# A change to a kernel

A Trainium2 kernel in raw Bass. Each change is traced through the code before it is run; then its result is given, and at the end why.

## The inputs

The reference program's inputs, by name, type and shape:

~~~text
L0_attn_x: float32 [16, 256, 128]
L0_attn_W1: float32 [128, 128]
L0_attn_b1: float32 [128]
L0_attn_W2: float32 [128, 128]
L0_attn_b2: float32 [128]
L0_attn_Wg: float32 [3072, 128]
L0_attn_bg: float32 [3072]
L0_attn_Wo: float32 [128, 1024]
L0_attn_bo: float32 [128]
L0_ffn_keys: float32 [16, 128]
L0_ffn_w1: float32 [16, 512, 128]
L0_ffn_b1: float32 [16, 512]
L0_ffn_w2: float32 [16, 128, 512]
L0_ffn_b2: float32 [16, 128]
L0_ffn_rw: float32 [16, 128]
L0_ffn_rb: float32 [16]
L1_attn_Wq: float32 [128, 128]
L1_attn_Wk: float32 [128, 128]
L1_attn_Wv: float32 [128, 128]
L1_attn_Wo: float32 [128, 128]
L1_attn_bo: float32 [128]
L1_attn_Aq: float32 [16, 128]
L1_attn_Bq: float32 [128, 16]
L1_attn_Ak: float32 [16, 128]
L1_attn_Bk: float32 [128, 16]
L1_attn_Av: float32 [16, 128]
L1_attn_Bv: float32 [128, 16]
L1_attn_Ao: float32 [16, 128]
L1_attn_Bo: float32 [128, 16]
L1_ffn_wf: float32 [128, 128]
L1_ffn_uf: float32 [128, 128]
L1_ffn_bf: float32 [128]
L1_ffn_wi: float32 [128, 128]
L1_ffn_ui: float32 [128, 128]
L1_ffn_bi: float32 [128]
L1_ffn_wc: float32 [128, 128]
L1_ffn_uc: float32 [128, 128]
L1_ffn_bc: float32 [128]
L1_ffn_wo: float32 [128, 128]
L1_ffn_uo: float32 [128, 128]
L1_ffn_bo: float32 [128]
L1_ffn_in_c: float32 [128]
~~~

## The kernel

This version passes the check below. Parts that the changes do not touch are left out, as marked.

~~~python
import concourse.bass as bass
from concourse import mybir
from contextlib import ExitStack
DT = mybir.dt
fp32, bf16, i32, u32 = DT.float32, DT.bfloat16, DT.int32, DT.uint32
ACT = mybir.ActivationFunctionType
ALU = mybir.AluOpType
B, N, D = 16, 256, 128
TOK = B * N
TT = N // 128
H, DH = 16, 64
PAIRS = H // 2
WINDOW = 64
SCALE0 = DH ** -0.5
E, TOPK, F = 16, 4, 512
FC = F // 128
H1, DH1 = 16, 8
SCALE1 = DH1 ** -0.5
RANK, LORA = 16, 1.0 / 16
NPART = 3
MROW = 64
NMAX = NPART * H // 2
BIG = 1.0e30
EPS = 1e-5
GT = 128
# ... lines 26 to 32 stand in the diff
WCOLS = WA + WB
def batch_loop(eng, front, end, back, body):
    for b in range(front):
        body(b)
    with eng.Fori(front, end) as b:
        body(b)
    for b in range(end, end + back):
        body(b)
# ... lines 41 to 44 left out
    def before(self, b, k=0):
# ... lines 46 to 74 left out
def build(nc, t, out):
    ctx = ExitStack()
    with ctx:
        def sb(name, shape, dt=fp32, c=ctx):
            return c.enter_context(nc.sbuf_tensor(name, shape, dt))
        def sem(name):
            return ctx.enter_context(nc.semaphore(name))
        psum = ctx.enter_context(nc.psum_tensor("psum", [128, 8 * 512], fp32))
        bank = [psum[:, i * 512:(i + 1) * 512] for i in range(8)]
        ident = sb("ident", [128, 128])
        x_all = sb("x_all", [128, B * TT, D])
        wall = sb("wall", [128, E, WCOLS])
        posf_all = sb("posf_all", [128, B * TT * TOPK])
        pos_all = sb("pos_all", [128, B * TT * TOPK], u32)
        gate_all = sb("gate_all", [128, B, TT * TOPK])
        count = sb("count", [128, E])
        first_row = sb("first_row", [128, E])
# ... lines 92 to 94 left out
        delta = sb("delta", [128, E])
# ... lines 96 to 165 left out
        cw = sb("cw", [128, 4, D])
        cwqk = sb("cwqk", [128, 2, D])
        lora_a = sb("lora_a", [RANK, 4, D])
        lora_b = sb("lora_b", [RANK, 4, D])
        gw = sb("gw", [128, 4, D])
        gu = sb("gu", [128, 4, D])
        gcol = sb("gcol", [128, 4])
        bo1 = sb("bo1", [128, D])
        bo2 = sb("bo2", [128, D])
        identb = sb("identb", [128, 128], bf16)
# ... lines 176 to 180 left out
        shift = qst[0][:, :, :].rearrange("q h n -> q (h n)").bitcast(fp32).rearrange("q (n e) -> q n e", e=E)
# ... lines 182 to 184 left out
        c2 = sb("c2", [128, N])
        e2 = ExitStack()
        xg = sb("xg", [128, 4, D], c=e2)
        xgT = sb("xgT", [128, 4, GT], c=e2)
        wA = sb("wA", [128, 4, WA], c=e2)
        wB = sb("wB", [128, 4, WB], c=e2)
# ... lines 191 to 199 stand in the diff
        x2T = sb("x2T", [128, 3, N])
        parts = sb("parts", [128, NPART, 2 * N], bf16)
        rest = sb("rest", [128, 2 * N])
# ... lines 203 to 223 left out
        UP = [psum[:, 0:1024], psum[:, 1024:2048]]
# ... lines 225 to 227 left out
        ys = nc.dram_tensor("ys", (NT * GT, D), fp32, kind="Internal").ap()
# ... lines 229 to 231 left out
        names = """w_in xT_in0 xT_in1 xT_in2 xT_in3 wg_in rest_in x_in wall_in cst cst2 went_on hA_mm hA_act hB_mm h_ready
            qk_mm q_ev k_ev v_mm v_ev hv_ready
            scores shifted_ready exps rinv_ready pn_ready pn1_ready pt_mm ptA_ev ptB_ev pv_mm ot_ev wo_mm yT_ev
            m_y var_ready pow_ready x1c_ready m_x x1T_ready m_l mask_ready m_r pos_ready xsq_ready x1_kept scat exp_w top_ready
            ksq_ready rmat_ready a_done plan_ready zrow_ready plan_out plan_in pad_in
# ... lines 237 to 243 stand in the diff
        def is_pair(b, p, off):
            return 0 <= 8 * b + p + off < 8 * B if isinstance(b, int) else True
        def is_batch(b, off):
            return 0 <= b + off < B if isinstance(b, int) else True
        def need(eng, name, n):
            if not isinstance(n, int) or n > 0:
                eng.wait_ge(s[name], n)
        def need_alone(eng, name, n):
            if not isinstance(n, int) or n > 0:
                eng.wait_ge(s[name], n)
                eng.sem_inc(s["went_on"], 1)
# ... lines 255 to 259 left out
        def has(b, off):
            return 0 <= b + off < B if isinstance(b, int) else True
# ... lines 262 to 268 left out
        OB, TO, MIS = bank[5][:, 0:N], bank[5][:, N:2 * N], [bank[6], bank[7]]
# ... lines 270 to 274 left out
            need(eng, f"free{use[0]}", tally[use[0]].before(b, use[1] + done))
        def need_x2T_x3T(eng, b):
            need(eng, f"free{TX[0]}", tally[TX[0]].before(b))
# ... lines 278 to 284 stand in the diff
        block = ctx.enter_context(nc.Block())
        NCH = TOK // 512
        @block.sync
        def _(sp):
            def load(dst, src, signal):
                dst = dst[:, :, :] if len(dst.shape) == 3 else dst[:, :]
                sp.dma_start(dst, t[src]).then_inc(s[signal], 16)
            for dst, src in ((w1, "w1T"), (w2, "w2T"), (cols, "colsA")):
                load(dst, src, "w_in")
            for c in range(4):
                sp.dma_start(hT[:, c * (TOK // 4):(c + 1) * (TOK // 4)], t["xT"][:, c * (TOK // 4):(c + 1) * (TOK // 4)]).then_inc(s[f"xT_in{c}"], 16)
            load(wg, "wgT", "wg_in")
            for dst, src in ((ident, "ident"), (bv, "bvB"), (keysT, "keysT"), (rwT, "rwT"), (rconst, "rbB"), (wo, "woT")):
# ... lines 298 to 303 stand in the diff
            sp.wait_ge(s["plan_ready"], 1)
            sp.dma_start(plan_d, plan2[:, :, :].rearrange("q k c -> q (k c)")).then_inc(s["plan_out"], 16)
            sp.wait_ge(s["zrow_ready"], 1)
            for e in range(3):
                pad(sp, e)
            sp.wait_ge(s["plan_out"], 16)
            sp.dma_start(plan[:, :], plan_d.rearrange("(o t) c -> o (t c)", o=1)).then_inc(s["plan_in"], 16)
            for e in range(3, E // 2):
                pad(sp, e)
            sp.wait_ge(s["plan_in"], 16)
            sp.wait_ge(s["pad_in"], 16 * (E + 1))
            sp.wait_ge(s["a_done"], 4)
            def row_of(n):
                at = 2 * n + 1
                src = plan[0:1, at:at + 1] if isinstance(n, int) else plan[0:1, bass.ds(at, 1)]
                return sp.value_load(src, min_val=0, max_val=DUMMY)
            def load_rows(n, buf):
                need_alone(sp, "tin_mm", n - 3)
                sp.dma_start(xg[:, buf, :], xs[bass.ds(row_of(n), GT), :]).then_inc(s[f"xg_in{buf}"], 16)
            def store_rows(n, buf):
                need_alone(sp, "yrow_ready", n + 2)
                need_alone(sp, "ys_out", 8 * n)
                sp.dma_start(ys[bass.ds(n * GT, 2 * GT), :].rearrange("(a p) d -> p a d", a=2), yrow[:, buf:buf + 2, :]).then_inc(s["ys_out"], 16)
# ... lines 327 to 343 stand in the diff
                    spread_maxima(b, TMB, par, 1)
                if has(b, 2):
                    load = (par + 2) % 3
                    need_alone(sp, "parts_ready", b + 3)
                    need_alone(sp, "stk", 16 * NSTK * (b + 2))
                    for w in range(2):
                        sp.dma_start(qkd[w].rearrange("a r n -> r a n"), parts[:, :, w * N:(w + 1) * N]).then_inc(s["qkd_out"], 16)
# ... lines 351 to 354 left out
                    for qa in range(NPART):
                        count = NPART - qa
                        sp.dma_start(kst[load][DH1 * n:DH1 * (n + count), :, :], rows[1, 0:DH1 * count, :, :]).then_inc(s["stk"], 16)
                        for k in range(count):
                            sp.dma_start(qst[load][DH1 * (n + k):DH1 * (n + k + 1), :, :], rows[0, DH1 * qa:DH1 * (qa + 1), :, :]).then_inc(s["stk"], 16)
                        n += count
                    sp.dma_start(qst[load][MROW:MROW + NMAX, :, :], no_maxima).then_inc(s["stk"], 16)
                if has(b, 1):
                    spread_maxima(b, TMA, (par + 1) % 3, 0)
            def spread_maxima(b, use, slot, half):
                need_alone(sp, f"free{use[0]}", tally[use[0]].before(b, use[1] + 1))
                hh = H1 // 2
                sp.dma_start(qst[slot][MROW:MROW + NMAX, half * hh:half * hh + hh, :],
                             mrow[:, half, :].rearrange("q (o n) -> q o n", o=1).to_broadcast([NMAX, hh, N])).then_inc(s["mrow_in"], 16)
            no_maxima = zeros.bitcast(bf16).rearrange("(q h) n -> q h n", h=H1)
            sp.wait_ge(s["zeros_out"], 16 * NMAX * H1 // 128)
            sp.wait_ge(s["cleared"], 2)
            attention_loop(sp, attention)
            for c in range(B // 4):
                sp.wait_ge(s["fin_ready"], c + 1)
                sp.dma_start(out[c * 4 * N:(c + 1) * 4 * N, :].rearrange("(n p) d -> p n d", p=128), x_all[:, 8 * c:8 * c + 8, :]).then_inc(s["out_done"], 16)
            sp.wait_ge(s["out_done"], 16 * B // 4)
        @block.gpsimd
        def _(pool):
# ... lines 379 to 394 left out
            g.memset(count[:, :], 0.0).then_inc(s["cst"], 1)
# ... lines 396 to 402 left out
            def body(b):
                for p in range(8):
                    if p == 5 and is_batch(b, 1):
                        need(pool, "v_mm", 4 * b + 4)
                        g.tensor_copy(hV[:, :], hT[:, bass.ds((b + 1) * N, N)]).then_inc(s["hv_ready"], 1)
# ... lines 408 to 410 left out
                    if p == 5 and is_batch(b, -1):
                        need(pool, "x1c_ready", b)
                        g.tensor_copy(x_all[:, bass.ds((b - 1) * TT, TT), :], x1c[:, :, :]).then_inc(s["x1_kept"], 1)
                    if p < 4 and is_batch(b, -2):
                        if p == 0:
                            need_alone(pool, "pos_ready", b - 1)
                        for k in (2 * p, 2 * p + 1):
                            nc.gpsimd.indirect_dma_start(
                                out=xs, out_offset=bass.IndirectOffsetOnAxis(pos[:, k:k + 1], 0),
                                in_=x1c[:, k // TOPK, :], in_offset=None).then_inc(s["scat"], 16)
                    if is_pair(b, p, 0):
                        par = p % 2
                        for h in range(2):
                            need_alone(pool, "rinv_ready", 2 * pair(b, p) + (h + 1))
                            for it in range(TT - h):
                                n = 2 * h + it
                                x = P[:, par, it, h, 0:(N - WINDOW if it == 0 else N)]
                                g.tensor_scalar(x, x, rinv[:, par, n:n + 1], None, ALU.mult).then_inc(s["pn_ready"], 1)
            batch_loop(pool, 2, B - 1, 3, body)
            pool.wait_ge(s["scat"], 16 * B * TT * TOPK)
# ... lines 431 to 436 left out
            def select_rows():
                rows = kst[0][MROW:MROW + NMAX, :, :]
                g.drain()
                for half in range(2):
                    r = rows[:, half * H1 // 2:(half + 1) * H1 // 2, :]
                    for k in range(NPART):
                        g.affine_select(out=r, in_=r, compare_op=ALU.not_equal, fill=1.0, base=-k * H1 // 2,
                                        pattern=[[-1, H1 // 2], [0, N]], channel_multiplier=1)
                        g.drain()
            def select_copy(k):
                g.drain()
# ... lines 448 to 457 stand in the diff
                g.drain()
                w //= 2
            g.tensor_tensor(at, at, shift[:, :, 0:1], ALU.add)
            g.drain()
            g.tensor_copy(pos_all[:, :], posf_all[:, :])
# ... lines 463 to 470 left out
            g.memset(v32[:, :, :, :, DH1:DH1 + 1], 1.0).then_inc(s["cleared"], 1)
            pool.wait_ge(s["wB_ready"], NT)
            clear(2)
# ... lines 474 to 502 stand in the diff
                    g.tensor_copy(x_all[:, bass.ds((b - 1) * TT, TT), :], x3c[:, :, :]).then_inc(s["x3_kept"], 1)
                if has(b, 3):
# ... lines 505 to 513 stand in the diff
            def new_state(b):
                if has(b, -2):
                    need_alone(pool, "gate_act", b - 1)
                    g.tensor_scalar(tf[:, :], tf[:, :], 1.0, 0.5, ALU.add, ALU.mult)
                    g.tensor_scalar(ti[:, :], ti[:, :], 1.0, None, ALU.add)
                    g.drain()
                    g.tensor_tensor(c2[:, :], c2[:, :], tf[:, :], ALU.mult)
                    g.tensor_tensor(tg[:, :], tg[:, :], ti[:, :], ALU.mult)
# ... lines 522 to 540 stand in the diff
            g.tensor_tensor(xo, xo, per_batch(state), ALU.add).then_inc(s["h_pre_last"], 1)
            for c in range(GROUPS):
                if c == 1:
                    pool.wait_ge(s["h_act"], GROUPS)
                    g.tensor_tensor(xt, xt, xo, ALU.add).then_inc(s["last_sum"], 1)
                pool.wait_ge(s["var3_ready"], c + 1)
                g.tensor_tensor(rstd2[:, c, :], ve2[:, c, :], minus_half[:, :], ALU.pow).then_inc(s["pow3_ready"], 1)
        @block.tensor
        def _(pe):
            mm = nc.tensor.matmul
            pe.wait_ge(s["w_in"], 48)
            def qk(b, p, n):
# ... lines 553 to 558 left out
                mm(J[:, N:2 * N], wg[:, H * DH + r * 128:H * DH + (r + 1) * 128], tok, start=True, stop=True).then_inc(s["qk_mm"], 1)
            def vproj(nv, half, jt):
                need(pe, "v_ev", nv)
                c0 = 2 * H * DH + half * 512
                mm(M[:, :], hV[:, jt * 128:(jt + 1) * 128], wg[:, c0:c0 + 512], start=True, stop=True).then_inc(s["v_mm"], 1)
            for c in range(NCH + 1):
                if c < NCH:
# ... lines 566 to 569 left out
                    mm(bank[c % 2][:, :], w1[:, :], hT[:, c * 512:(c + 1) * 512], start=True, stop=True).then_inc(s["hA_mm"], 1)
                if c >= 1:
# ... lines 572 to 574 left out
                    mm(bank[2 + c % 2][:, :], w2[:, :], h1[:, (c - 1) % 2, :], start=True, stop=True).then_inc(s["hB_mm"], 1)
# ... lines 576 to 582 left out
            mm(M[:, 0:E], ones[:, :], ksq[:, :], start=True, stop=True).then_inc(s["ksq_ready"], 1)
# ... lines 584 to 588 left out
            def body(b):
                for p in range(8):
                    par, par1 = p % 2, (p - 1) % 2
# ... lines 592 to 655 left out
            def after_attention(b, p):
# ... lines 657 to 671 left out
                if p == 7:
# ... lines 673 to 677 left out
                    mm(M[:, E:2 * E], onesb[:, :], mask[:, 0, :], start=False, stop=True)
                    mm(M[:, 2 * E:3 * E], onesb[:, :], mask[:, 0, :], start=True, stop=False)
                    mm(M[:, 2 * E:3 * E], onesb[:, :], mask[:, 1, :], start=False, stop=True).then_inc(s["m_r"], 1)
            batch_loop(pe, 2, B - 1, 2, body)
            pe.wait_ge(s["wall_in"], 16)
# ... lines 683 to 688 stand in the diff
                need(pe, f"xg_in{buf}", loads)
# ... lines 690 to 716 stand in the diff
                        need(pe, "wB_ready", n - 1)
                        need(pe, "yrow_ready", n - 3)
# ... lines 719 to 725 stand in the diff
                nxt = (par + 1) % 3
                for p in range(8):
                    if has(b, 0):
# ... lines 729 to 736 left out
                    off, j = quad(b, p)
                    if p % 2 == 0 and has(b, off):
# ... lines 739 to 742 left out
                        for jt in range(TT):
                            for r in range(4):
                                hd = 4 * j + r
                                last = mm(OB[32 * r:32 * r + 32, 0:N], v32[:, vpar, jt, hd, :], pc[:, hd // 2 % 4, r % 2, jt, :],
                                          start=(jt == 0), stop=(jt == TT - 1))
                        last.then_inc(s["pv_full"], 1)
                    if p == 4 and has(b, -2):
# ... lines 750 to 755 stand in the diff
                    if p % 2 == 1 and has(b, off):
                        need(pe, "o_free", 4 * b + (p - 1) // 2)
                        for it in range(TT):
                            last = nc.tensor.transpose(TO[:, it * 128:(it + 1) * 128], oTc[:, it * 128:(it + 1) * 128], ident[:, :])
# ... lines 760 to 762 left out
                    if p == 1 and has(b, 2):
                        need_free(pe, b, QK)
                        need_x2T_x3T(pe, b)
                        mm(shared(QK)[:, 0:N], cwqk[:, 0, :], x2T[:, (par + 2) % 3, :], start=True, stop=True)
                        mm(shared(QK)[:, N:2 * N], cwqk[:, 1, :], x2T[:, (par + 2) % 3, :], start=True, stop=True).then_inc(s[f"full{QK[0]}"], 1)
                    if p == 2 and has(b, -1):
                        need_free(pe, b, TOT)
                        need(pe, "to_free", 4 * b)
# ... lines 771 to 777 stand in the diff
                        last.then_inc(s[f"full{VP[0]}"], 1)
                    if p == 3 and has(b, -1):
                        need_free(pe, b, WO)
# ... lines 781 to 824 left out
            pe.wait_ge(s["scan_done"], B + 1)
            for it in range(TT):
                last = mm(SB[0][:, it * D:(it + 1) * D], c2[:, it * 128:(it + 1) * 128], gu[:, 3, :], start=True, stop=True)
            last.then_inc(s["state_mm"], 1)
        @block.scalar
        def _(act):
            sc = nc.scalar
            act.wait_ge(s["w_in"], 48)
            def qk_evac(b, p, n):
                r = (p + 7) % 8
                need(act, "qk_mm", n + 1)
                sc.activation(qT[:, r, :], J[:, 0:N], ACT.Identity, bias=cols[:, 3 + r:4 + r]).then_inc(s["q_ev"], 1)
                sc.activation(kT[:, r, :], J[:, N:2 * N], ACT.Identity, bias=cols[:, 3 + PAIRS + r:4 + PAIRS + r]).then_inc(s["k_ev"], 1)
            for c in range(NCH + 1):
                if c < NCH:
# ... lines 840 to 842 left out
                    sc.activation(h1[:, c % 2, :], bank[c % 2][:, :], ACT.Silu, bias=cols[:, 0:1]).then_inc(s["hA_act"], 1)
                if c >= 1:
                    act.wait_ge(s["hB_mm"], c)
                    sc.activation(hT[:, (c - 1) * 512:c * 512], bank[2 + c % 2][:, :], ACT.Identity, bias=cols[:, 1:2]).then_inc(s["h_ready"], 1)
# ... lines 847 to 850 left out
            def body(b):
                for p in range(8):
                    par, par1 = p % 2, (p - 1) % 2
# ... lines 854 to 858 left out
                    if is_pair(b, p, -2):
                        need(act, "pt_mm", 2 * pair(b, p, -1))
                        need(act, "pv_mm", pair(b, p, -3))
                        sc.activation(PT[:, par, 1, WINDOW:2 * N], PTB[:, WINDOW:2 * N], ACT.Copy).then_inc(s["ptB_ev"], 1)
                    if is_pair(b, p, -1):
                        need(act, "rinv_ready", 2 * pair(b, p))
                        x = P[:, par1, 1, 1, :]
                        sc.activation(x, x, ACT.Identity, scale=rinv[:, par1, 3:4]).then_inc(s["pn1_ready"], 1)
                    if p == 5 and is_batch(b, -1):
                        need(act, "m_x", b)
                        sc.activation(x1T[:, :], M[:, 0:N], ACT.Copy).then_inc(s["x1T_ready"], 1)
                    if is_pair(b, p, 0):
                        need(act, "pt_mm", 2 * pair(b, p) - 2 if not isinstance(b, int) or 8 * b + p > 1 else 0)
                        for h in range(2):
                            for it in range(TT):
# ... lines 874 to 876 left out
                                last = sc.activation(P[:, par, it, h, 0:w], shifted[:, par, it, h, 0:w], ACT.Exp, scale=-1.0,
                                                     bias=least[:, par, n:n + 1], accum_out=rowsum[:, par, n:n + 1])
# ... lines 879 to 881 left out
                    if p == 5 and is_batch(b, -1):
                        for it in range(TT):
                            sc.activation(sqj[:, :], x1c[:, it, :], ACT.Square, accum_out=xsq[:, it:it + 1]).then_inc(s["xsq_ready"], 1)
                            need(act, "xsq_ready", 2 * b - 1 + it)
                    if p == 2 and is_batch(b, -1):
                        need(act, "wo_mm", 8 * b)
                        need(act, "m_y", b - 1)
                        sc.activation(yT[:, :], Y[:, 0:N], ACT.Identity, bias=cols[:, 2:3]).then_inc(s["yT_ev"], 1)
            batch_loop(act, 2, B - 1, 2, body)
            for k in range(0, E, 4):
                act.wait_ge(s["b2_mm"], k + 4)
                sc.copy(wall[:, k:k + 4, WA + FC * D:WCOLS], psum[:, k * D:(k + 4) * D].rearrange("q (e d) -> q e d", e=4))
            act.drain().then_inc(s["a_done"], 1)
            act.wait_ge(s["plan_ready"], 1)
            act.wait_ge(s["zrow_ready"], 1)
            for e in range(E // 2, E + 1):
# ... lines 898 to 912 stand in the diff
                    if has(b, 0):
                        need(act, "st_full", 8 * b + p + 1)
                        need(act, "pv_full", 4 * b + (p // 2 - 1))
                        sc.activation(pc[:, p % 4, :, :, :].rearrange("q h j n -> q (h j n)"), ST, ACT.Exp, scale=SCALE1).then_inc(s["exps1"], 1)
                    if p % 2 == 0 and has(b, off):
                        need(act, "pv_full", 4 * b + p // 2)
                        need(act, "to_full", 4 * b + (p // 2 - 1))
                        sc.activation(oTc[:, :], OB, ACT.Copy).then_inc(s["o_free"], 1)
# ... lines 921 to 927 stand in the diff
                        last.then_inc(s[f"free{VP[0]}"], 1)
                    if p == 1 and has(b, 0):
                        maxima_row(b, TMB, 1)
                    if p == 1 and has(b, 2):
                        need_full(act, b, QK)
                        need(act, "qkd_out", 32 * (b + 2))
                        sc.activation(parts[:, 0, :], shared(QK)[:, :], ACT.Copy).then_inc(s["a1_ready"], 1)
                    if p == 4 and has(b, -2):
# ... lines 936 to 947 stand in the diff
                            last = sc.activation(x2T[:, par, :], shared(TX)[:, 0:N], ACT.Copy)
# ... lines 949 to 957 stand in the diff
                    act.wait_ge(s["h_pre"], c + 1)
                else:
                    act.wait_ge(s["h_pre_last"], 1)
                sc.activation(xo_all[:, 8 * c:8 * c + 8, :], xo_all[:, 8 * c:8 * c + 8, :], ACT.Tanh).then_inc(s["h_act"], 1)
            for c in range(GROUPS):
                act.wait_ge(s["scale_ready"], c + 1)
# ... lines 964 to 966 left out
                last.then_inc(s["fin_ready"], 1)
        @block.vector
        def _(dve):
# ... lines 970 to 975 left out
            v.tensor_scalar(first_row[:, :], first_row[:, :], 16.0, None, ALU.mult).then_inc(s["rmat_ready"], 1)
# ... lines 977 to 986 left out
            def body(b):
                for p in range(8):
                    par, par1 = p % 2, (p - 1) % 2
                    if is_pair(b, p, -2):
                        need(dve, "pv_mm", pair(b, p, -3))
                        need(dve, "pt_mm", 2 * pair(b, p, -2) + 1)
                        v.tensor_copy(PT[:, par, 0, WINDOW:2 * N], PTA[:, WINDOW:2 * N]).then_inc(s["ptA_ev"], 1)
# ... lines 994 to 997 left out
                    if is_pair(b, p, 0):
                        for h, bk in ((0, S0), (1, S1)):
                            need_alone(dve, "scores", 2 * pair(b, p) + (h + 1))
                            for it in range(TT):
# ... lines 1002 to 1004 left out
                                v.tensor_tensor_reduce(out=shifted[:, par, it, h, 0:w], in0=bk[:, c0:c0 + w],
                                                       in1=band[:, it, 0:w], scale=-SCALE0, scalar=3.0e38, op0=ALU.add, op1=ALU.min,
                                                       accum_out=least[:, par, n:n + 1]).then_inc(s["shifted_ready"], 1)
# ... lines 1008 to 1065 left out
                    if p == 7:
# ... lines 1067 to 1078 left out
                        v.tensor_copy(pos[:, :], posf[:, :]).then_inc(s["pos_ready"], 1)
# ... lines 1080 to 1116 left out
            v.drain().then_inc(s["plan_ready"], 1)
            v.tensor_tensor(past[:, :], ncum[:, :], ntile[:, :], ALU.subtract)
            v.drain()
            v.scalar_tensor_tensor(past[:, :], past[:, :], float(GT), first_row[:, :], ALU.mult, ALU.subtract)
# ... lines 1121 to 1128 stand in the diff
                return dve.value_load(src, min_val=0, max_val=E - 1)
            def weights_A(e, par):
                v.tensor_copy(wA[:, par, :], wall[:, bass.ds(e, 1), 0:WA].rearrange("q o c -> q (o c)")).then_inc(s["wA_ready"], 1)
            def weights_B(e, par):
                v.tensor_copy(wB[:, par, :], wall[:, bass.ds(e, 1), WA:WCOLS].rearrange("q o c -> q (o c)")).then_inc(s["wB_ready"], 1)
            def rows_T(n, buf):
                need(dve, "tin_mm", n + 1)
                v.tensor_copy(xgT[:, buf, :], TI[buf % 2][:, 0:GT]).then_inc(s["xgT_ready"], 1)
            for n in range(2):
                first = expert_of(n)
# ... lines 1139 to 1167 stand in the diff
                        weights_A(e, q)
                        need(dve, "up_mm", 4 * n - 4)
                        rows_T(n + 2, q)
# ... lines 1171 to 1184 stand in the diff
                for h in (2 * p, 2 * p + 1):
                    need(dve, "s_full", H1 * (b + 1) + (h + 1))
                    v.tensor_reduce(out=mx[:, :, h], in_=SB[(par + 1 + h) % 3].rearrange("q (i n) -> q i n", i=TT),
                                    axis=mybir.AxisListType.X, op=ALU.max).then_inc(s["max_done"], 1)
# ... lines 1189 to 1199 left out
            def norm_tiles(b):
                first = 0 if has(b, 3) else TT
                outs = [x2c[:, it, :] for it in range(TT)] if has(b, 3) else []
                return sums[:, first:, :], outs + ([x3c[:, it, :] for it in range(TT)] if has(b, -1) else [])
            def norms_start(b):
                if has(b, 3):
                    need(dve, "comb_done", b + 4)
                if has(b, -1):
                    need_full(dve, b, WO)
                    need(dve, "x2_kept", b)
                    v.tensor_tensor(res2, shared(WO)[:, 0:N].rearrange("q (i d) -> q i d", i=TT), x_all[:, bass.ds((b - 1) * TT, TT), :], ALU.add).then_inc(s[f"free{WO[0]}"], 1)
# ... lines 1211 to 1213 left out
                moments(v, x, n, st2, mv2[:, 0], nh2[:, 0, 0:n], ve2[:, 0, 0:n]).then_inc(s["var2_ready"], 1)
# ... lines 1215 to 1230 left out
            def attention(b, par):
                for p in range(8):
# ... lines 1233 to 1236 left out
                    off, j = quad(b, p)
                    if p % 2 == 1 and has(b, off):
                        need(dve, "to_full", 4 * b + (p - 1) // 2)
                        o = TO.rearrange("q (i r c) -> q i r c", i=TT, r=4)
                        v.reciprocal(dinv[:, :, :], o[:, :, :, DH1])
                        v.drain()
                        for it in range(TT):
# ... lines 1244 to 1261 stand in the diff
            v.tensor_tensor(state[:, :, :], SB[0][:, 0:N].rearrange("q (i d) -> q i d", i=TT), bo2[:, :].rearrange("q (o d) -> q o d", o=1).to_broadcast([128, TT, D]), ALU.add)
            v.drain().then_inc(s["state_ready"], 1)
            for c in range(GROUPS - 1):
                xo, xt = group(c)
                v.tensor_tensor(xo, xo, per_batch(state), ALU.add).then_inc(s["h_pre"], 1)
            def squared(c):
                x, h = x_all[:, 8 * c:8 * c + 8, :], xo_all[:, 8 * c:8 * c + 8, :]
                if c < GROUPS - 1:
                    dve.wait_ge(s["h_act"], c + 1)
                    v.tensor_tensor(x, x, h, ALU.add)
                    v.drain()
                else:
                    dve.wait_ge(s["last_sum"], 1)
                moments(v, x, 8, st2, mv2[:, c], nh2[:, c, :], ve2[:, c, :]).then_inc(s["var3_ready"], 1)
            def scales(c):
                dve.wait_ge(s["pow3_ready"], c + 1)
                refine(v, rstd2[:, c, :], nh2[:, c, :], u2[:, :])
                v.scalar_tensor_tensor(shift2[:, c, :], mv2[:, c, :, 0], -1.0, rstd2[:, c, :], ALU.mult, ALU.mult).then_inc(s["scale_ready"], 1)
            dve.wait_ge(s["x3_kept"], B + 1)
# ... lines 1281 to 1296 left out
    for dst, src in (("w1T", "attn_W1"), ("w2T", "attn_W2"), ("wgT", "attn_Wg"), ("keysT", "ffn_keys"), ("rwT", "ffn_rw")):
# ... lines 1298 to 1331 left out
~~~

## The check

Each version is built for the chip and then run in the instruction-level simulator with its race detector on. The run must end, and the outputs must be finite and agree with the reference within bounds. A version can fail by a data race, a semaphore race, a deadlock, NaN or inf, wrong values, a read of memory that it has not written, or a refusal by the build. The simulator fills memory that was never written with NaN and refuses most reads of bytes that still belong to an earlier tile. The race detector takes semaphore waits and drains, with what follows from them, as order. Queue order serves between TensorE's matmuls and transposes, except in the row-tile case below; on another engine it does not order a compute instruction's write after an earlier compute instruction's read, whatever the distance. It also counts as data races, when nothing orders them, two engines on one PSUM bank and 32-partition quadrant, reads included; two matmuls from different row tiles of one tiling mode into one bank and quadrant; and two Pool instructions in which different Q7 cores both read or both write the same 16 partitions, the cores being counted from each operand's start partition. A wait on an engine's compute instruction covers its earlier compute instructions. Most reads of SBUF or PSUM bytes last written under another tensor's name are refused, padding included.

## Change 1, to the kernel above

~~~diff
--- before.py
+++ after.py
@@ -26,7 +26,8 @@
 CAP = TOK + GT
 DUMMY = E * CAP
 NT = (TOK * TOPK + E * (GT - 1)) // GT
-NT += -NT % 4
+TURN = 8
+NT += -NT % TURN
 ROWS = DUMMY + GT
 WA = F + FC
 WB = FC * D + D
@@ -191,9 +192,9 @@
         hid = sb("hid", [128, 4, FC, GT], c=e2)
         yrow = sb("yrow", [128, 4, D], c=e2)
         e2.close()
-        yk = sb("yk", [128, TT * TOPK, D])
-        posc = sb("posc", [128, TT * TOPK], u32)
-        gcur = sb("gcur", [128, TT * TOPK])
+        yk = sb("yk", [128, 3, TT * TOPK, D])
+        posc = sb("posc", [128, 2, TT * TOPK // 2], u32)
+        gcur = sb("gcur", [128, 3, TT * TOPK])
         sums = sb("sums", [128, 2 * TT, D])
         acc, res2 = sums[:, 0:TT, :], sums[:, TT:2 * TT, :]
         x2c = sb("x2c", [128, TT, D])
@@ -237,7 +238,7 @@
             b2_mm xg_in0 xg_in1 xg_in2 xg_in3 tin_mm xgT_ready wA_ready wB_ready up_mm hid_ready dn_mm yrow_ready ys_out
             cw_in lora_mm c_set cleared mrow_in to_full to_free st_full exps1 s_full max_done pv_full o_free full0 full1 free0 free1 a1_ready parts_ready
             qkd_out stk zeros_out nm_ready x2_ready x2_kept x3_ready x3_kept gate_act scan_done
-            yk_in comb_done var2_ready pow2_ready posc_ready state_mm state_ready h_pre h_pre_last last_sum var3_ready pow3_ready scale_ready h_act fin_ready out_done""".split()
+            yk_in0 yk_in1 gates_in weighed comb_done var2_ready pow2_ready posc_ready state_mm state_ready h_pre h_pre_last last_sum var3_ready pow3_ready scale_ready h_act fin_ready out_done""".split()
         s = {n: sem(n) for n in names}
         def pair(b, p, off=0):
             return 8 * b + (p + off)
@@ -278,7 +279,7 @@
         def quad(b, p):
             return (-1, 3) if p < 2 else (0, p // 2 - 1)
         def is_tile(i, p, off):
-            return 0 <= 4 * i + p + off < NT if isinstance(i, int) else True
+            return 0 <= TURN * i + p + off < NT if isinstance(i, int) else True
         def pad(eng, e):
             at = eng.value_load(pad_at[0:1, e:e + 1], min_val=0, max_val=DUMMY) if e < E else DUMMY
             eng.dma_start(xs[bass.ds(at, GT), :], zrow[:, :]).then_inc(s["pad_in"], 16)
@@ -298,6 +299,9 @@
                 load(dst, src, "rest_in")
             sp.dma_start(x_all[:, :, :], t["x"].rearrange("(n p) d -> p n d", p=128)).then_inc(s["x_in"], 16)
             load(wall[:, :, 0:WA + FC * D + 1], "wall", "wall_in")
+            sp.wait_ge(s["wo_mm"], PAIRS * B)
+            for dst, src in ((cw, "cw"), (lora_a, "lora_a"), (lora_b, "lora_b"), (gw, "gw"), (gu, "gu"), (gcol, "gcol"), (bo1, "bo1"), (bo2, "bo2")):
+                load(dst, src, "cw_in")
             sp.wait_ge(s["zrow_ready"], 1)
             for k in range(0, NMAX * H1, 128):
                 sp.dma_start(zeros[k:k + 128, :], zrow[:, :]).then_inc(s["zeros_out"], 16)
@@ -327,17 +331,13 @@
             for n in range(4):
                 load_rows(n, n)
             def body(i):
-                for p in range(4):
-                    n = 4 * i + p
+                for p in range(TURN):
+                    n = TURN * i + p
                     if is_tile(i, p, 4):
-                        load_rows(n + 4, p)
+                        load_rows(n + 4, p % 4)
                     if p % 2 == 1 and is_tile(i, p, -5):
                         store_rows(n - 5, (p - 5) % 4)
-                if isinstance(i, int) and i == 0:
-                    for dst, src in ((cw, "cw"), (lora_a, "lora_a"), (lora_b, "lora_b"), (gw, "gw"), (gu, "gu"), (gcol, "gcol"),
-                                     (bo1, "bo1"), (bo2, "bo2")):
-                        load(dst, src, "cw_in")
-            batch_loop(sp, 2, NT // 4 - 1, 2, body)
+            batch_loop(sp, 2, NT // TURN - 1, 2, body)
             sp.wait_ge(s["ys_out"], 8 * NT)
             def attention(b, par):
                 if has(b, 0):
@@ -448,10 +448,11 @@
                 g.tensor_copy(kst[k][MROW:MROW + NMAX, :, :].rearrange("q h n -> q (h n)").bitcast(fp32),
                               kst[0][MROW:MROW + NMAX, :, :].rearrange("q h n -> q (h n)").bitcast(fp32))
             npos = B * TT * TOPK
-            pool.wait_ge(s["plan_ready"], 3)
+            pool.wait_ge(s["plan_ready"], 2)
+            for e in range(E):
+                g.tensor_scalar(shift[:, :, e], posf_all[:, :], first_row[:, e:e + 1], delta[:, e:e + 1], ALU.is_ge, ALU.mult)
+            g.drain()
             at = posf_all[:, :].rearrange("q (n o) -> q n o", o=1)
-            g.tensor_tensor(shift[:, :, :], shift[:, :, :], delta[:, :].rearrange("q (o e) -> q o e", o=1).to_broadcast([128, npos, E]), ALU.mult)
-            g.drain()
             w = E // 2
             while w:
                 g.tensor_tensor(shift[:, :, 0:w], shift[:, :, 0:w], shift[:, :, w:2 * w], ALU.add)
@@ -474,29 +475,24 @@
             select_copy(2)
             g.drain().then_inc(s["cleared"], 1)
             pool.wait_ge(s["ys_out"], 8 * NT)
-            def fetch(b):
-                if has(b, 4):
-                    g.tensor_copy(posc[:, :], pos_all[:, bass.ds((b + 4) * TT * TOPK, TT * TOPK)]).then_inc(s["posc_ready"], 1)
-                    need_alone(pool, "posc_ready", b + 5)
-                    need_alone(pool, "comb_done", b + 4)
-                    for n in range(TT * TOPK):
-                        g.indirect_dma_start(out=yk[:, n, :], out_offset=None, in_=ys,
-                                             in_offset=bass.IndirectOffsetOnAxis(posc[:, n:n + 1], 0)).then_inc(s["yk_in"], 16)
+            def fetch(b, par, half):
+                if has(b, 5):
+                    slot, count = (par + 2) % 3, TT * TOPK // 2
+                    need_alone(pool, f"yk_in{half}", 16 * count * (b + 5))
+                    if half == 0:
+                        need_alone(pool, "comb_done", b + 3)
+                        g.tensor_copy(gcur[:, slot, :], gate_all[:, bass.ds(b + 5, 1), :].rearrange("q o k -> q (o k)")).then_inc(s["gates_in"], 1)
+                    first = bass.ds((b + 5) * TT * TOPK + count * half, count)
+                    g.tensor_copy(posc[:, half, :], pos_all[:, first]).then_inc(s["posc_ready"], 1)
+                    need_alone(pool, "posc_ready", 2 * (b + 5) + (half + 1))
+                    for n in range(count):
+                        g.indirect_dma_start(out=yk[:, slot, count * half + n, :], out_offset=None, in_=ys,
+                                             in_offset=bass.IndirectOffsetOnAxis(posc[:, half, n:n + 1], 0)).then_inc(s[f"yk_in{half}"], 16)
             def deviations(b):
                 if has(b, 3) or has(b, -1):
                     n = TT * (has(b, 3) + has(b, -1))
                     need_alone(pool, "var2_ready", b + 4)
                     g.tensor_tensor(rstd2[:, 0, 0:n], ve2[:, 0, 0:n], minus_half[:, 0:n], ALU.pow).then_inc(s["pow2_ready"], 1)
-            def weigh(b):
-                if has(b, 4):
-                    need(pool, "yk_in", 16 * TT * TOPK * (b + 5))
-                    g.tensor_copy(gcur[:, :], gate_all[:, bass.ds(b + 4, 1), :].rearrange("q o k -> q (o k)"))
-                    g.drain()
-                    g.tensor_tensor(yk[:, :, :], yk[:, :, :], gcur[:, :].rearrange("q (n o) -> q n o", o=1).to_broadcast([128, TT * TOPK, D]), ALU.mult)
-                    g.drain()
-                    y4 = yk[:, :, :].rearrange("q (i k) d -> q i k d", i=TT)
-                    g.tensor_tensor(y4[:, :, 0:2, :], y4[:, :, 0:2, :], y4[:, :, 2:4, :], ALU.add)
-                    g.drain()
             def keep(b):
                 if has(b, -1):
                     need(pool, "x3_ready", b)
@@ -505,9 +501,12 @@
                     need_alone(pool, "x2_ready", b + 4)
                     g.tensor_tensor(x_all[:, bass.ds((b + 3) * TT, TT), :], x2c[:, :, :],
                                     bo1[:, :].rearrange("q (o d) -> q o d", o=1).to_broadcast([128, TT, D]), ALU.add).then_inc(s["x2_kept"], 1)
-            def combine(b):
+            def combine(b, par):
                 if has(b, 4):
-                    y4 = yk[:, :, :].rearrange("q (i k) d -> q i k d", i=TT)
+                    need_alone(pool, "weighed", 2 * (b + 5))
+                    y4 = yk[:, (par + 1) % 3, :, :].rearrange("q (i k) d -> q i k d", i=TT)
+                    g.tensor_tensor(y4[:, :, 0:2, :], y4[:, :, 0:2, :], y4[:, :, 2:4, :], ALU.add)
+                    g.drain()
                     g.tensor_tensor(acc, y4[:, :, 0, :], y4[:, :, 1, :], ALU.add)
                     g.drain()
                     g.tensor_tensor(acc, acc, x_all[:, bass.ds((b + 4) * TT, TT), :], ALU.add).then_inc(s["comb_done"], 1)
@@ -522,19 +521,19 @@
                     g.drain()
                     g.tensor_tensor(c2[:, :], c2[:, :], tg[:, :], ALU.add).then_inc(s["scan_done"], 1)
             def outputs(b, par):
-                fetch(b)
                 deviations(b)
-                weigh(b)
+                fetch(b, par, 0)
                 keep(b)
-                combine(b)
+                combine(b, par)
                 new_state(b)
+                fetch(b, par, 1)
             pool.sem_inc(s["x3_kept"], 1)
-            for b in range(-4, 3):
+            for b in range(-5, 2):
                 outputs(b, b % 3)
             with pool.Fori(0, 3) as i:
                 for k in range(3):
-                    outputs(3 * i + (3 + k), k)
-            for b in range(B - 4, B + 2):
+                    outputs(3 * i + (2 + k), (2 + k) % 3)
+            for b in range(B - 5, B + 2):
                 outputs(b, b % 3)
             xo, xt = group(GROUPS - 1)
             pool.wait_ge(s["state_ready"], 1)
@@ -683,6 +682,11 @@
             for e in range(E):
                 b2 = wall[:, e, WA + FC * D:WA + FC * D + 1].to_broadcast([128, D])
                 mm(psum[:, e * D:(e + 1) * D], b2, ident[:, :], start=True, stop=True).then_inc(s["b2_mm"], 1)
+            pe.wait_ge(s["cw_in"], 128)
+            pe.wait_ge(s["pos_ready"], B)
+            for k in range(4):
+                last = mm(MIS[1][:, k * D:(k + 1) * D], lora_a[:, k, :], lora_b[:, k, :], start=True, stop=True)
+            last.then_inc(s["lora_mm"], 1)
             pe.drain().then_inc(s["a_done"], 1)
             pe.wait_ge(s["a_done"], 4)
             def rows_in(n, buf, loads):
@@ -690,27 +694,20 @@
                 need(pe, "xgT_ready", n - 1)
                 nc.tensor.transpose(TI[buf % 2][:, 0:GT], xg[:, buf, :], ident[:, :]).then_inc(s["tin_mm"], 1)
             rows_in(0, 0, 16)
+            pe.wait_ge(s["c_set"], 1)
             rows_in(1, 1, 16)
             def tiles(i):
-                if isinstance(i, int) and i == 1:
-                    pe.wait_ge(s["cw_in"], 128)
-                    pe.wait_ge(s["xgT_ready"], 6)
-                    for k in range(4):
-                        last = mm(MIS[1][:, k * D:(k + 1) * D], lora_a[:, k, :], lora_b[:, k, :], start=True, stop=True)
-                    last.then_inc(s["lora_mm"], 1)
-                for p in range(4):
-                    n, two = 4 * i + p, p % 2
+                for p in range(TURN):
+                    n, two = TURN * i + p, p % 2
                     if is_tile(i, p, 0):
                         need(pe, "xgT_ready", n + 1)
                         need(pe, "wA_ready", n + 1)
                         need(pe, "hid_ready", 4 * n - 4)
                         for f in range(FC):
                             at = (f // 2) * 512 + (f % 2) * GT
-                            mm(UP[two][:, at:at + GT], wA[:, p, f * 128:(f + 1) * 128], xgT[:, p, :], start=True, stop=True).then_inc(s["up_mm"], 1)
-                    if isinstance(i, int) and i == 1 and p == 1:
-                        pe.wait_ge(s["c_set"], 1)
+                            mm(UP[two][:, at:at + GT], wA[:, p % 4, f * 128:(f + 1) * 128], xgT[:, p % 4, :], start=True, stop=True).then_inc(s["up_mm"], 1)
                     if is_tile(i, p, 2):
-                        rows_in(n + 2, (p + 2) % 4, 16 * (i + (p + 2) // 4) + 16)
+                        rows_in(n + 2, (p + 2) % 4, 16 * (i * (TURN // 4) + (p + 2) // 4) + 16)
                     if is_tile(i, p, -2):
                         m = (p - 2) % 4
                         need(pe, "hid_ready", 4 * n - 4)
@@ -719,7 +716,7 @@
                         for f in range(FC):
                             last = mm(DN[two][:, 0:D], hid[:, m, f, :], wB[:, m, f * D:(f + 1) * D], start=(f == 0), stop=(f == FC - 1))
                         last.then_inc(s["dn_mm"], 1)
-            batch_loop(pe, 2, NT // 4 - 1, 2, tiles)
+            batch_loop(pe, 2, NT // TURN - 1, 2, tiles)
             pe.wait_ge(s["c_set"], 1)
             pe.wait_ge(s["cleared"], 2)
             def attention(b, par):
@@ -750,6 +747,7 @@
                         need(pe, "scan_done", b - 1)
                         need_x2T_x3T(pe, b)
                         gates(b, GA)
+                    if p == 6 and has(b, -2):
                         gates(b, GB)
                     if p == 5 and has(b, 1):
                         maxima_T(b, TMA, 0, 2 * b + 3)
@@ -771,7 +769,7 @@
                         for it in range(TT):
                             last = nc.tensor.transpose(shared(TOT)[:, it * 128:(it + 1) * 128], otok[:, it, :], ident[:, :])
                         last.then_inc(s[f"full{TOT[0]}"], 1)
-                    if p == 2 and has(b, 1):
+                    if p == 3 and has(b, 1):
                         need_free(pe, b, VP)
                         for jt in range(TT):
                             last = mm(shared(VP)[:, jt * D:(jt + 1) * D], x2T[:, nxt, jt * 128:(jt + 1) * 128], cw[:, 2, :], start=True, stop=True)
@@ -898,15 +896,15 @@
                 pad(act, e)
             act.wait_ge(s["a_done"], 4)
             def tiles(i):
-                for p in range(4):
-                    n, two = 4 * i + p, p % 2
+                for p in range(TURN):
+                    n, two = TURN * i + p, p % 2
                     if is_tile(i, p, 0):
                         need(act, "dn_mm", n - 3)
                         for f in range(FC):
                             at = (f // 2) * 512 + (f % 2) * GT
                             need(act, "up_mm", 4 * n + (2 * (f // 2) + 2))
-                            sc.activation(hid[:, p, f, :], UP[two][:, at:at + GT], ACT.Gelu, bias=wA[:, p, F + f:F + f + 1]).then_inc(s["hid_ready"], 1)
-            batch_loop(act, 2, NT // 4 - 1, 2, tiles)
+                            sc.activation(hid[:, p % 4, f, :], UP[two][:, at:at + GT], ACT.Gelu, bias=wA[:, p % 4, F + f:F + f + 1]).then_inc(s["hid_ready"], 1)
+            batch_loop(act, 2, NT // TURN - 1, 2, tiles)
             def attention(b, par):
                 for p in range(8):
                     off, j = quad(b, p)
@@ -921,7 +919,7 @@
                     if p == 2 and has(b, -1):
                         need_full(act, b, TOT)
                         sc.activation(oT[:, :], shared(TOT)[:, 0:N], ACT.Copy).then_inc(s[f"free{TOT[0]}"], 1)
-                    if p == 2 and has(b, 1):
+                    if p == 3 and has(b, 1):
                         need_full(act, b, VP)
                         for jt in range(TT):
                             last = sc.activation(v32[:, (par + 1) % 3, jt, :, 0:DH1], shared(VP)[:, jt * D:(jt + 1) * D].rearrange("q (h d) -> q h d", h=H1), ACT.Copy)
@@ -936,12 +934,15 @@
                         need_full(act, b, GA)
                         sc.activation(tf[:, :], shared(GA)[:, 0:N], ACT.Tanh, bias=gcol[:, 0:1], scale=0.5)
                         sc.activation(ti[:, :], shared(GA)[:, N:2 * N], ACT.Tanh, bias=gcol[:, 1:2], scale=0.5).then_inc(s[f"free{GA[0]}"], 1)
-                    if p == 4 and has(b, -2):
+                    if p == 6 and has(b, -2):
                         need_full(act, b, GB)
                         sc.activation(tg[:, :], shared(GB)[:, 0:N], ACT.Tanh, bias=gcol[:, 2:3]).then_inc(s["gate_act"], 1)
                         sc.activation(xo_all[:, bass.ds((b - 2) * TT, TT), :].rearrange("q i d -> q (i d)"), shared(GB)[:, N:2 * N], ACT.Copy).then_inc(s[f"free{GB[0]}"], 1)
                     if p == 5 and has(b, 1):
                         maxima_row(b, TMA, 0)
+                    if p in (5, 6) and has(b, 3) and has(b, 4):
+                        if not (isinstance(b, int) and b == -3):
+                            weigh(b, par, p - 5)
                     if p == 7 and (has(b, 3) or has(b, -1)):
                         need_full(act, b, TX)
                         if has(b, 3):
@@ -949,9 +950,21 @@
                         if has(b, -1):
                             last = sc.activation(x3T[:, :], shared(TX)[:, N:2 * N], ACT.Copy)
                         last.then_inc(s[f"free{TX[0]}"], 1)
+                    if p == 7 and isinstance(b, int) and b == -3:
+                        for half in range(2):
+                            weigh(b, par, half)
+            def weigh(b, par, half):
+                slot, count = (par + 1) % 3, TT * TOPK // 2
+                need(act, f"yk_in{half}", 16 * count * (b + 5))
+                need(act, "gates_in", b + 5)
+                for n in range(count * half, count * half + count):
+                    last = sc.activation(yk[:, slot, n, :], yk[:, slot, n, :], ACT.Identity, scale=gcur[:, slot, n:n + 1])
+                last.then_inc(s["weighed"], 1)
             def maxima_row(b, use, half):
                 need_full(act, b, use)
                 sc.activation(mrow[:, half, :], shared(use).bitcast(bf16)[0:NMAX, 0:N], ACT.Copy).then_inc(s[f"free{use[0]}"], 1)
+            for half in range(2):
+                weigh(-4, -4 % 3, half)
             attention_loop(act, attention)
             for c in range(GROUPS):
                 if c < GROUPS - 1:
@@ -1121,8 +1134,20 @@
             v.drain()
             v.tensor_copy(delta[:, 0:1], past[:, 0:1])
             v.tensor_tensor(delta[:, 1:E], past[:, 1:E], past[:, 0:E - 1], ALU.subtract).then_inc(s["plan_ready"], 1)
+            dve.wait_ge(s["lora_mm"], 1)
+            for k in range(2):
+                v.scalar_tensor_tensor(cwqk[:, k, :].rearrange("q (d h) -> q h d", h=H1), MIS[1][:, k * D:(k + 1) * D].rearrange("q (h d) -> q h d", h=H1), LORA,
+                                       cw[:, k, :].rearrange("q (h d) -> q h d", h=H1), ALU.mult, ALU.add)
+            v.scalar_tensor_tensor(cw[:, 2:4, :], MIS[1][:, 2 * D:4 * D].rearrange("q (k d) -> q k d", k=2), LORA, cw[:, 2:4, :], ALU.mult, ALU.add)
+            v.drain().then_inc(s["c_set"], 1)
             dve.wait_ge(s["wall_in"], 16)
             dve.wait_ge(s["a_done"], 4)
+            v.tensor_copy(identb[:, :], ident[:, :])
+            v.tensor_scalar(gu[:, :, :], gu[:, :, :], 0.5, None, ALU.mult)
+            v.tensor_scalar(gcol[:, 0:2], gcol[:, 0:2], 0.5, None, ALU.mult)
+            v.memset(c2[:, :], 0.0)
+            v.drain()
+            v.tensor_scalar(c2[:, :], c2[:, :], gcol[:, 3:4], 2.0, ALU.add, ALU.mult).then_inc(s["scan_done"], 1)
             dve.wait_ge(s["plan_in"], 16)
             def expert_of(n):
                 src = plan[0:1, 2 * n:2 * n + 1] if isinstance(n, int) else plan[0:1, bass.ds(2 * n, 1)]
@@ -1139,29 +1164,9 @@
                 weights_A(first, n)
                 rows_T(n, n)
                 weights_B(first, n)
-            def add_lora():
-                dve.wait_ge(s["cw_in"], 128)
-                dve.wait_ge(s["lora_mm"], 1)
-                for k in range(2):
-                    v.scalar_tensor_tensor(cwqk[:, k, :].rearrange("q (d h) -> q h d", h=H1), MIS[1][:, k * D:(k + 1) * D].rearrange("q (h d) -> q h d", h=H1), LORA,
-                                           cw[:, k, :].rearrange("q (h d) -> q h d", h=H1), ALU.mult, ALU.add)
-                v.scalar_tensor_tensor(cw[:, 2:4, :], MIS[1][:, 2 * D:4 * D].rearrange("q (k d) -> q k d", k=2), LORA, cw[:, 2:4, :], ALU.mult, ALU.add)
-                v.drain().then_inc(s["c_set"], 1)
-            def prepare():
-                v.tensor_copy(identb[:, :], ident[:, :])
-                v.tensor_scalar(gu[:, :, :], gu[:, :, :], 0.5, None, ALU.mult)
-                v.tensor_scalar(gcol[:, 0:2], gcol[:, 0:2], 0.5, None, ALU.mult)
-                v.memset(c2[:, :], 0.0)
-                v.drain()
-                v.tensor_scalar(c2[:, :], c2[:, :], gcol[:, 3:4], 2.0, ALU.add, ALU.mult).then_inc(s["scan_done"], 1)
-                npos = B * TT * TOPK
-                v.tensor_tensor(shift[:, :, :], posf_all[:, :].rearrange("q (n o) -> q n o", o=1).to_broadcast([128, npos, E]),
-                                first_row[:, :].rearrange("q (o e) -> q o e", o=1).to_broadcast([128, npos, E]), ALU.is_ge).then_inc(s["plan_ready"], 1)
             def tiles(i):
-                for p in range(4):
-                    n, q = 4 * i + p, (p + 2) % 4
-                    if isinstance(i, int) and i == 1 and p == 0:
-                        add_lora()
+                for p in range(TURN):
+                    n, q = TURN * i + p, (p + 2) % 4
                     if is_tile(i, p, 2):
                         e = expert_of(n + 2)
                         need(dve, "hid_ready", 4 * n - 4)
@@ -1171,14 +1176,12 @@
                     if is_tile(i, p, -2):
                         m = (p - 2) % 4
                         need(dve, "dn_mm", n - 1)
-                        need(dve, "ys_out", 16 * ((n - 4) // 2) if isinstance(n, int) else 32 * i + (16 * ((p - 4) // 2)))
+                        need(dve, "ys_out", 16 * ((n - 4) // 2) if isinstance(n, int) else 8 * TURN * i + (16 * ((p - 4) // 2)))
                         v.tensor_tensor(yrow[:, m, :], DN[p % 2][:, 0:D], wB[:, m, FC * D:FC * D + D], ALU.add).then_inc(s["yrow_ready"], 1)
                     if is_tile(i, p, 2):
                         need(dve, "yrow_ready", n - 1)
                         weights_B(e, q)
-                if isinstance(i, int) and i == 1:
-                    prepare()
-            batch_loop(dve, 2, NT // 4 - 1, 2, tiles)
+            batch_loop(dve, 2, NT // TURN - 1, 2, tiles)
             def row_maxima(b, p, par):
                 if not has(b, 1):
                     return
@@ -1244,18 +1247,18 @@
                             last = v.tensor_tensor(otok[:, it, 32 * j:32 * j + 32].rearrange("q (r c) -> q r c", r=4), o[:, it, :, 0:DH1],
                                                    dinv[:, it, :].rearrange("q (r o) -> q r o", o=1).to_broadcast([128, 4, DH1]), ALU.mult)
                         v.drain().then_inc(s["to_free"], 1)
-                    if p == 3 and (has(b, 3) or has(b, -1)):
+                    if p == 4 and (has(b, 3) or has(b, -1)):
                         norms_start(b)
-                    if p == 4 and (has(b, 3) or has(b, -1)):
+                    if p == 6 and (has(b, 3) or has(b, -1)):
                         norms_end(b)
-                    row_maxima(b, p, par)
-                    if p == 1 and has(b, 2):
+                    if p == 2 and has(b, 2):
                         need(dve, "a1_ready", b + 3)
                         v.tensor_tensor(rest[:, :], shared(QK)[:, :], parts[:, 0, :], ALU.subtract).then_inc(s[f"free{QK[0]}"], 1)
                         v.drain()
                         v.tensor_copy(parts[:, 1, :], rest[:, :])
                         v.drain()
                         v.tensor_tensor(parts[:, 2, :], rest[:, :], parts[:, 1, :], ALU.subtract).then_inc(s["parts_ready"], 1)
+                    row_maxima(b, p, par)
             attention_loop(dve, attention)
             dve.wait_ge(s["state_mm"], 1)
             need(dve, f"free{GB[0]}", tally[GB[0]].before(B + 2))
~~~

### Trace

1. The hunks in order, without judgement.
- Constants: `TURN = 8`, and NT is rounded to it.
- Buffers: `yk` gets three slots, `posc` two halves, `gcur` three slots.
- Semaphores: `yk_in0`, `yk_in1`, `gates_in` and `weighed` replace `yk_in`.
- SP: the `cw_in` loads move up behind `wo_mm`; the tile body has eight steps.
- Pool: `shift` is computed on Pool behind `plan_ready` 2; `weigh` is removed, `fetch` is split in halves, `combine` waits on `weighed`, and the trips start at -5.
- PE: the lora matmuls (MIS[1], bank 7) move before `a_done`; GB goes to p 6 and VP to p 3.
- ACT: `weigh` is added; GB and VP move to match.
- DVE: lora and preparation move before the tiles; norms move to p 4 and p 6, `parts` to p 2, and `row_maxima` goes last.

2. Tile counts. (16384 + 2032)//128 = 143, and either rounding gives 144, so `ys` keeps its size. There are 18 turns: bodies 0 and 1, Fori 2..16, then bodies 17 and 18. In turn 18, n = 144, 145 serve tiles 142, 143 through offset -2, and SP's p = 1 and 3 store 140 and 142. Every tile and store is covered once.

3. Slots and waits with TURN 8. At i = 2, p = 6, `rows_in(24, 0, ...)` waits 16*(2*2+2)+16 = 112; row 24 is the seventh load of buffer 0, so 112 is exact. DVE's symbolic wait at i = 2, p = 5 is 128 + 16*0 = 128, and 16*((21-4)//2) is also 128. `wA`, `xgT` and `hid` use p % 4. A store at p = 5 has slot 0 and row 8i, also slot 0.

4. Bank 7 at the lora matmuls. Could they meet another engine there? The b2 matmuls fill columns 0 to 2047, banks 0 to 3, which ACT copies. PE waits `pos_ready` B, behind the last batch's position work. DVE reads MIS[1] after `lora_mm`, then raises `c_set`, and PE waits `c_set` before `rows_in(1, 1, 16)`. Only `rows_in(0, ...)` on TI[0] runs beside it; the old code guarded the odd buffer with `c_set` in the same way. Whether DVE reads the phase's PSUM after `pos_ready` is in left-out lines.

5. Start-up cycles. SP waits `wo_mm` 128, matching eight per batch in ACT's `8 * b`. PE then gets `cw_in` 128 = 8 loads of 16, runs lora and raises `a_done`. DVE raises `plan_ready` 1 and 2 before `lora_mm`, and waits `a_done` 4 only afterwards. No printed wait points backwards. DVE's reads of `cw`, `gu` and `gcol` follow the DMA through PE's `cw_in` wait and `lora_mm`.

6. Early writes. The `cw` loads and `cwqk` may now come before `a_done` 4, where they used to follow it. Do these bytes still serve the first phase? The allocation lines are left out. The `wo_mm` wait covers readers through the output projection; `plan_ready` 2 ends a chain through the last router results; Pool waits for its scatters. No overlap is printed, so this remains a risk.

7. Pool's `shift`. Inputs `posf_all`, `first_row` and `delta` are DVE results; `plan_ready` 2 rides on the last write of `delta` and covers the earlier ones. Two fp32 `[128, 1]` scalars share a dtype. For each e the result is (pos >= first_row) * delta, equal to the two removed passes. A drain precedes the tree sum.

8. Slots of `yk`. Batch b+5 goes to (par+2)%3, batch b+4 is weighed and combined in (par+1)%3. At b = -5, par = 1: slot 0. At b = -4, par = 2: weigh slot 0. The Fori covers b = 2..10 with par (2+k)%3, and explicit trips run 11..17. Batch 3 (b = -2) reuses batch 0's slot and waits `comb_done` 1, which is batch 0's combine. That combine waited for `weighed` 2, so ACT's reads of the `gcur` slot are ordered as well.

9. `posc` and the DMA counts. Half h of batch b+5 waits `yk_in{h}` 64*(b+5), so earlier gathers have finished reading that half of `posc`. `posc_ready` reaches 2*(b+5)+half+1 in issue order. ACT waits the same 64*(b+5) for batch b+4; batch b+5's gathers start only after that total is full, so no newer increment can stand in. The Trainium skill's DMA page says only a full count shows landing; it is used.

10. Weigh trips. ACT weighs batch 0 before its loop, batch 1 at b = -3 p 7, and batch 15 at b = 11. Each adds 2 to `weighed`, against `combine`'s 2*(b+5). Inside a Fori `has` is always true, so a symbolic b = 12 would wait for a batch 16; the definition of `attention_loop` is left out. The old Pool loop ran 3..11 with offset 4, and the explicit -3 test fits a similar loop.

11. Cycle through Pool and ACT. `weigh(b)` needs both halves of `fetch(b-1)`; the second half follows `new_state(b-1)`, whose `gate_act` comes from ACT's step b-1, p 6. `combine(b)` waits for `weigh` at p 5 and 6, which does not need `outputs(b)`. DVE's norms at p 4 need `combine(b-1)`. The chain only goes backwards.

12. Moves on PE and DVE. VP still precedes WO in the code and follows TOT. GB now follows TMA: if they shared a bank, `tally` would count GB first and PE would stop at p 5. The `use` tuples are left out; nine uses over two banks leave this open. ACT waits GB's full before overwriting `x3T` at p 7. `parts` at p 2 needs only `a1_ready` from p 1, and it precedes `row_maxima(2)`, so QK is freed without PE's p 2.

13. Overlay and space. `yk` grows by 8192 bytes over the closed e2 tiles, but its first gather follows `ys_out` 8*144 = 1152, behind every tile reader. Later tensors only move outward, so early clears beyond e2 stay beyond it. The total cannot be formed.

14. Weighing. Every printed count closes. The riskiest new access is ACT's in-place scaling of `yk`, closed by `need(act, f"yk_in{half}", 16 * count * (b + 5))` and, towards Pool, by `weighed`. Among what remains are early overlays, the bank order of GB against TMA, and space, all in unseen lines. The forecast is a pass with moderate confidence.

Verdict before the run: it passes the check (chance of passing: 66 in 100).

### Result

The version passed the check. It also gave the right result on a Trainium2 chip.

## Why change 1 passed

A near version failed with a data race:

~~~text
RaceCondition: Single-core race (core 0)
WRITE(posc) without proper synchronization with prior op READ(posc) that updates yk_in0 to 16, but this WRITE only waited on yk_in0 >= 0.
Prior Instruction I-1791 :  PL DMACopy out=[dt.float32@yk_set:[[3072, 128], [1, 128]]] in=[dt.float32@ys_set:[[128, 18432], [1, 128]], dt.uint32@posc_set:[[8, 128], [1, 1]], R[Pool_last_index_1789]] queue=qPoolDynamic mode=Copy oob_is_err=True cce_op=AluOpType.bypass single_packet=False ant_dge_precooked=False  update:S[yk_in0]+=16
Current Instruction I-1814 :  PL TensorCopy out=[dt.uint32@posc_set:[[8, 128], [1, 8]]] in=[dt.uint32@pos_all_set+8:[[128, 128], [1, 8]]]  update:S[posc_ready]++1
~~~

From that version to this one:

~~~diff
--- before.py
+++ after.py
@@ -194,5 +194,5 @@
         e2.close()
         yk = sb("yk", [128, 3, TT * TOPK, D])
-        posc = sb("posc", [128, TT * TOPK], u32)
+        posc = sb("posc", [128, 2, TT * TOPK // 2], u32)
         gcur = sb("gcur", [128, 3, TT * TOPK])
         sums = sb("sums", [128, 2 * TT, D])
@@ -479,13 +479,14 @@
                 if has(b, 5):
                     slot, count = (par + 2) % 3, TT * TOPK // 2
+                    need_alone(pool, f"yk_in{half}", 16 * count * (b + 5))
                     if half == 0:
                         need_alone(pool, "comb_done", b + 3)
                         g.tensor_copy(gcur[:, slot, :], gate_all[:, bass.ds(b + 5, 1), :].rearrange("q o k -> q (o k)")).then_inc(s["gates_in"], 1)
-                        g.tensor_copy(posc[:, :], pos_all[:, bass.ds((b + 5) * TT * TOPK, TT * TOPK)]).then_inc(s["posc_ready"], 1)
-                        need_alone(pool, "posc_ready", b + 6)
-                    need_alone(pool, f"yk_in{half}", 16 * count * (b + 5))
-                    for n in range(count * half, count * half + count):
-                        g.indirect_dma_start(out=yk[:, slot, n, :], out_offset=None, in_=ys,
-                                             in_offset=bass.IndirectOffsetOnAxis(posc[:, n:n + 1], 0)).then_inc(s[f"yk_in{half}"], 16)
+                    first = bass.ds((b + 5) * TT * TOPK + count * half, count)
+                    g.tensor_copy(posc[:, half, :], pos_all[:, first]).then_inc(s["posc_ready"], 1)
+                    need_alone(pool, "posc_ready", 2 * (b + 5) + (half + 1))
+                    for n in range(count):
+                        g.indirect_dma_start(out=yk[:, slot, count * half + n, :], out_offset=None, in_=ys,
+                                             in_offset=bass.IndirectOffsetOnAxis(posc[:, half, n:n + 1], 0)).then_inc(s[f"yk_in{half}"], 16)
             def deviations(b):
                 if has(b, 3) or has(b, -1):
~~~

The easiest place to break is `posc`. Pool's indirect gathers read their offsets from it asynchronously while Pool moves on to the next batch. In the near version `g.tensor_copy(posc[:, :], ...)` came before `need_alone(pool, f"yk_in{half}", 16 * count * (b + 5))`.

The message shows the result: I-1814 copies `pos_all_set+8`, batch 1, into all eight `posc` columns, while gather I-1791 of batch 0, which takes `yk_in0` to 16, has `posc` as input. At b = -4 `comb_done` is asked for b + 3 = -1, so `need_alone` emits nothing, and the write "only waited on yk_in0 >= 0". Both are issued from Pool, but issue order does not order a DMA's reads before a later write by a compute instruction. That rule comes from the message; the Trainium skill's DMA page says the ordering available is the full completion count.

Now each half has its own `posc[:, half, :]`, and the wait stands first. At b = -4 it asks for 64, the four batch-0 gathers of that half, before the copy. Splitting `posc` matters too: half 0's wait does not cover the half 1 gathers of the batch just fetched, which were issued after the half 0 gathers it counts and count on `yk_in1`.

The same total frees the columns and tells ACT's `weigh` that the rows have landed. `comb_done` b + 3 and `weighed` protect reuse of the three `yk` slots.

The trace in hindsight. The forecast was right. Step 9 decided it: 64*(b+5) per half makes the earlier gathers finish before that half of `posc` is rewritten, exactly the pair in the near message. Step 14 named the `yk` scaling as riskiest instead, closed by the same semaphores. A number is false: step 2, "There are 18 turns"; bodies 0 and 1, Fori 2..16, 17 and 18 make nineteen, the last a tail. Steps 4, 6, 10, 12 and 13 rested partly on left-out lines. The pass settles for this kernel the doubts over early overlays, `attention_loop`'s symbolic range, GB after TMA, and space.

To carry over. When indirect gathers are issued ahead and their offset buffer is reused, check that a wait for the full completion count of every gather reading those offsets, or an explicit Pool drain after those gathers, stands before a compute instruction rewrites the offsets, not merely before the next gather.
